# A change to a kernel

A Trainium2 kernel in raw Bass. Each change is traced through the code before it is run; then its result is given, and at the end why.

## The inputs

From the reference program:

~~~python
kernel_name = 'mk_seq_postln_d1_jaxref_r4_6ea376'
~~~

The reference program's inputs, by name, type and shape:

~~~text
L0_attn_x: float32 [1, 4096, 256]
L0_attn_Wqkv_w: float32 [256, 256]
L0_attn_Wqkv_b: float32 [256]
L0_attn_U: float32 [16, 32]
L0_attn_Wo_w: float32 [256, 256]
L0_ffn_w1_w: float32 [1024, 256]
L0_ffn_w1_s: float32 [1024]
L0_ffn_w2_w: float32 [1024, 256]
L0_ffn_w2_s: float32 [1024]
L0_ffn_h1_w: float32 [1024, 1024]
L0_ffn_h1_s: float32 [1024]
L0_ffn_h2_w: float32 [1024, 1024]
L0_ffn_h2_s: float32 [1024]
L0_ffn_w3_w: float32 [256, 1024]
L0_ffn_w3_s: float32 [256]
~~~

## The kernel

This version passes the check below. Parts that the changes do not touch are left out, as marked.

~~~python
import itertools
from contextlib import ExitStack
import numpy as np
import concourse.bass as bass
from concourse import mybir
F32, F32R, BF16, I32 = mybir.dt.float32, mybir.dt.float32r, mybir.dt.bfloat16, mybir.dt.int32
ALU = mybir.AluOpType
ACT = mybir.ActivationFunctionType
AX = mybir.AxisListType
P = 128
N, D, H = 4096, 256, 16
DK = D // H
HALF = DK // 2
NT = N // P
QW = 512
NQ = N // QW
TQ = QW // P
HT = NT // H
KT = N // P
DC = D // P
HID = 1024
HC = HID // P
VW = 32
BL = 4
NBLK = H // BL
KQ = 8
KEYS = KQ * P
QPB = KT // KQ
PAIRS = 2 * KT
NB_ALL = NQ * NBLK
SLOTS = 3
RING = 6
ROUND = 1.5 * 2.0 ** 23
EPS = 1e-5
YS = 2
XB, FB = 3, 4
WCHUNKS = (2 * DC * HID + 2 * HC * HID + HC * D) // QW
SUM_LOW, SUM_HIGH = 1e-26, 1e37
SHIFT = 0.04
WPIECES = [2 * DC * HID // QW, HC * HID // QW, HC * HID // QW, HC * D // QW]
XT, PR, KT_, KG, KN, KM, QT_, QN, WS, WT = "XT", "PR", "KT", "KG", "KN", "KM", "QT", "QN", "WS", "WT"
BEFORE = [(XT, 0, 0), (PR, 0, 0), (PR, 1, 0), (XT, 0, 1), (PR, 0, 1), (PR, 1, 1), (KT_, 0, 0), (KT_, 1, 0), (KG, 0, 0),
          (KG, 1, 0), (KN, 0, 0), (QT_, 0, 0), (QT_, 1, 0), (QN, 0, 0), (KT_, 0, 1), (KT_, 1, 1), (KG, 0, 1), (KG, 1, 1),
# ... lines 44 to 50 stand in the diff
            assert _u + KT * (_g - 2) not in SETUP_AT
            SETUP_AT[_u + KT * (_g - 2)] = (_what, _i, _g)
AFTER = {(PR, 1, 0): [("keys", 0)], (PR, 1, 1): [("queries", 0)], (KT_, 1, 0): [("keys", 1)],
         (KG, 0, 1): [("quantise", 2)], (PR, 1, 2): [("queries", 1)], (QT_, 1, 1): [("queries", 2)]}
for _g in range(2, NQ):
    AFTER[QT_, 1, _g] = [("keys", _g)]
    if _g > 2:
        AFTER[PR, 1, _g] = [("queries", _g)]
    if _g < NQ - 1:
        AFTER[KG, 1, _g] = [("quantise", _g + 1)]
# ... lines 61 to 70 stand in the diff
    for _u, _at in LATE_AT.items():
        if KT * _b + _u not in LATE_NUMBER:
            continue
        for _what, (_v, _place) in zip((0, 1, "sums"), _at):
            PLACES.setdefault((KT * _b + _v, _place), []).append((_what, KT * _b + _u))
ACT_PAIRS = [(_u, _s) for _u in range(NB_ALL * KT) for _s in range(1 if _u in LATE_NUMBER else 2)]
IN_UNIT = {}
for _p, (_u, _s) in enumerate(ACT_PAIRS):
    IN_UNIT.setdefault(_u, []).append(_p)
IN_RING = list(itertools.accumulate((int(_u not in LATE_NUMBER) for _u in range(NB_ALL * KT)), initial=0))
CHECK_UNITS = [KT * _b + _u for _b in range(1, 6) for _u in (3, 5, 10, 11, 13, 18, 20, 22, 23, 25)][:WCHUNKS]
PIECES = 4
PLACED_FROM = 205
FIRST_Y, FIRST_O, FIRST_X, FIRST_W = 6, (9, 12), (18, 21), 24
FIRST_LOAD = KT * (NB_ALL - 1) - 20
ROOT_BITS = 1597463007.0
POW2 = (-1.2068495750427246, 28.587703704833984, 353.92730712890625, 0.006471000611782074, -0.0013276472454890609,
        -1.2902637720108032)
LOG2E = 1.4426950408889634
TO_WHOLE = ROUND + 127.0
class Steps:
    def __init__(self, eng, sem, base=0):
        self.eng, self.sem, self.base, self.n = eng, sem, base, 0
    def did(self, ins):
        ins.then_inc(self.sem, 1)
        self.n += 1
    def settle(self):
        self.eng.wait_ge(self.sem, self.base + self.n)
def postln_block(nc, a, out):
    ctx = ExitStack()
    with ctx:
        def sb(name, shape, dt):
            return ctx.enter_context(nc.sbuf_tensor(name, shape, dt))
        def sem(name):
            return ctx.enter_context(nc.semaphore(name))
        KSD = nc.dram_tensor("KSD", (H, 2 * DK + 1, N), F32).ap()
        QSD = nc.dram_tensor("QSD", (H, 2 * DK + 2, N), F32).ap()
        ident = sb("ident", [P, P], F32)
        identb = sb("identb", [P, P], BF16)
        sgn = sb("sgn", [P, 2, DC, D], BF16)
        alpha = sb("alpha", [P, 2, D], F32)
        s3 = sb("s3", [P, D], F32)
        s12 = sb("s12", [P, 4, HC], F32)
        mx = sb("mx", [P, 2, 3, TQ], F32)
        ma = sb("ma", [P, 3, TQ], F32)
        qTb = sb("qTb", [P, TQ * DC, P], BF16)
        sm = sb("sm", [P, 8, H], F32)
        st = sb("st", [P, 2, TQ, 6], F32)
        mv = sb("mv", [P, 2, TQ, 2], F32)
        rs = sb("rs", [P, 2, 2, TQ], F32)
        yq = sb("yq", [P, TQ, D], F32)
        same = sb("same", [P, QW], F32)
        flag = sb("flag", [1, 2], I32)
        epsc = sb("epsc", [P, 1], F32)
        def scope(*shapes):
            with ExitStack() as life:
                return [life.enter_context(nc.sbuf_tensor(*shape)) for shape in shapes]
        def weight_tiles(life, exact):
            dt, tag = (F32R, "r") if exact else (F32, "f")
            return [life.enter_context(nc.sbuf_tensor(name + tag, shape, dt)) for name, shape in (
                ("w12", [P, 2, DC, HID]), ("wh1", [P, HC, HID]), ("wh2", [P, HC, HID]), ("w3", [P, HC, D]))]
        def mlp_memory(exact, weights):
            dt, tag, parts = (F32R, "r", 2) if exact else (F32, "f", 1)
            xb, yb, qb2, SL, hf, a, b, x1 = scope(
                ("xb" + tag, [P, XB * TQ, D], F32),
                ("yb" + tag, [P, TQ * D], F32),
                ("qb2" + tag, [P, TQ, D], BF16),
                ("SL" + tag, [P, 2, QW], F32),
                ("hf" + tag, [P, FB, QW], F32),
                ("hidden_a" + tag, [P, parts, HC, QW], dt),
                ("hidden_b" + tag, [P, parts, HC, QW], dt), ("x1T" + tag, [P, parts, DC, QW], dt))
            w12, h1, h2, w3 = weights
            return xb, yb, qb2, SL, hf, w12, [h1, h2], w3, [a, b], x1
        mlp = {}
        with ExitStack() as life:
            _, EXP = scope(("below_EXP", [P, (2 * DC + HC) * HID], F32), ("EXP", [P, 8, 2 * QW], F32))
# ... lines 147 to 156 stand in the diff
                ("LS", [P, NB_ALL, H], F32),
                ("rl", [P, H], F32),
                ("first_y", [P, TQ * D], F32),
                ("first_x", [P, TQ, D], F32))
            mlp[True] = mlp_memory(True, weights)
            first_x1T = mlp[True][9]
            first_qb = first_y[:, 0:TQ * D // 2].bitcast(BF16).rearrange("p (i d) -> p i d", d=D)
            MK, MQ, mrow = scope(("MK", [P, N], F32R), ("MQ", [P, N], F32R), ("mrow", [P, 2, P], F32R))
        with ExitStack() as life:
            mlp[False] = mlp_memory(False, weight_tiles(life, False))
        (TD, TP, xg, xq, qb, rq, rk, rkT, sqq, sqk, qhl, khl, sqr, kcr, rotq, rotk, bias, UTt, gblk, gblk_1, ones, nbk,
         kmp) = scope(
            ("TD", [P, 4 * QW], F32), ("TP", [P, 4 * QW], F32),
            ("xg", [P, 2, TQ, D], F32), ("xq", [P, TQ, D], F32), ("qb", [P, TQ, D], BF16),
            ("rq", [P, TQ, H, DK], F32), ("rk", [P, TQ, H, DK], F32), ("rkT", [P, 2, QW], F32),
            ("sqq", [P, 2, QW], F32R), ("sqk", [P, 2, QW], F32R),
            ("qhl", [P, 2, 2, QW], F32R), ("khl", [P, 2, 2, QW], F32R),
            ("sqr", [H, QW], F32R), ("kcr", [H, KEYS], F32R),
            ("rotq", [P, 2, NT, HALF], F32), ("rotk", [P, 2, HT * H * HALF], F32), ("bias", [P, D], F32),
            ("UTt", [2 * DK, P], F32), ("gblk", [P, P], F32), ("gblk_1", [P, P], F32), ("ones", [P, KEYS], F32),
            ("nbk", [P, 2, H], F32R), ("kmp", [H, 4 * H], F32))
        PS = ctx.enter_context(nc.psum_tensor("PS", [P, 8, QW], F32))
        ACC, MISC = PS[:, 6, :], PS[:, 7, :]
        MISCB = MISC.bitcast(BF16).rearrange("p (a b) -> p a b", b=P)
        SGNB = PS[:, 4, :].bitcast(BF16).rearrange("p (a b) -> p a b", b=P)
        flat = yq[:, :, :].rearrange("p i d -> p (i d)")
        W = [w.rearrange("p (c d) -> p c d", d=D) for w in (TD[:, 0:512], flat[:, 0:512])]
        WA = [w.rearrange("p (c d) -> p c d", d=D) for w in (TD[:, 512:1024], flat[:, 512:1024])]
        WB = [w.rearrange("p (c d) -> p c d", d=D) for w in (TP[:, 0:512], same[:, :])]
        WSG = [w.bitcast(BF16).rearrange("p (c d) -> p c d", d=D) for w in (TP[:, 512:768], accS[:, 0:256])]
        khl_1 = [w.bitcast(F32R).rearrange("p (i k) -> p i k", k=QW) for w in (
            first_y[:, :], first_x[:, :, :].rearrange("p i d -> p (i d)"))]
        khl_0 = [khl[:, p, :, :] for p in range(2)]
        qhl_0 = [qhl[:, p, :, :] for p in range(2)]
        wc = [yq[:, :, :].rearrange("p i d -> p (i d)")[:, k * QW:(k + 1) * QW] for k in range(2)]
        wc16 = accS[:, 0:QW // 2].bitcast(BF16)
        wp = [w[:, k * QW:(k + 1) * QW] for w in (first_y[:, :], first_x[:, :, :].rearrange("p i d -> p (i d)")) for k in range(2)]
        consts_in, tables_in, weights_in, x_in = (sem("consts_in"), sem("tables_in"), [sem(f"weights_in{k}") for k in range(2)],
                                                  [sem(f"x_in{k}") for k in range(2)])
        dve_set, pe_set, pool_set, dve_o = sem("dve_set"), sem("pe_set"), sem("pool_set"), sem("dve_o")
        dve_p, dve_c = sem("dve_p"), sem("dve_c")
        x_used, q_ready, proj_saved, qT_saved = sem("x_used"), sem("q_ready"), sem("proj_saved"), sem("qT_saved")
        rq_ready, rk_ready, rk_saved = sem("rq_ready"), sem("rk_ready"), sem("rk_saved")
        setup_full, setup_read = sem("setup_full"), sem("setup_read")
        q_high, k_high, q_abs, k_abs = sem("q_high"), sem("k_high"), sem("q_abs"), sem("k_abs")
        consts_ready, dve_s = sem("consts_ready"), sem("dve_s")
        q_stored, q_first, consts_first = sem("q_stored"), sem("q_first"), [sem(f"consts_first{k}") for k in range(2)]
        k_first = [sem(f"k_first{k}") for k in range(2)]
        q_out, k_out = [sem(f"q_out{g}") for g in range(NQ)], [sem(f"k_out{g}") for g in range(NQ)]
        consts_out = [sem(f"consts_out{b}") for b in range(NBLK)]
        k_loaded, attended = sem("k_loaded"), sem("attended")
        y_back, x_back = sem("y_back"), sem("x_back")
        w_in = {e: [sem(f"w_in{k}_{e}") for k in range(4)] for e in (True, False)}
        w_count = {True: [16 * n for n in WPIECES], False: [16] * 4}
        wc_in, dve_w, weights_checked = [sem(f"wc_in{k}") for k in range(PIECES)], sem("dve_w"), sem("weights_checked")
# ... lines 212 to 217 stand in the diff
            for name in ("k_in", "q_in", "y_out"):
                at[name] = [sem(f"{name}{k}_{tag}") for k in range(2)]
            at["rows"] = rows
            return at
        def wait_alone(eng, *waits):
            waits = [(sem, value if isinstance(value, int) else eng.to_reg(value)) for sem, value in waits]
            eng.wait_ge(consts_in, 16)
            for sem, value in waits:
                eng.wait_ge(sem, value)
        first, again = attempt("first", 3 * DK + 1), attempt("again", 3 * DK + 2)
        sums_checked, sums_T, flag_ready = sem("sums_checked"), sem("sums_T"), sem("flag_ready")
        least_weight, weights_T, exact_ready = sem("least_weight"), sem("weights_T"), sem("exact_ready")
        fy_in, fx_in, fy_ready, fyT_ready, fyT_saved = (sem("fy_in"), sem("fx_in"), sem("fy_ready"), sem("fyT_ready"),
                                                        sem("fyT_saved"))
        fo_ready, fo_read, fx1_ready, fx1T_ready, fx1T_split, dve_a = (
            sem("fo_ready"), sem("fo_read"), sem("fx1_ready"), sem("fx1T_ready"), sem("fx1T_split"), sem("dve_a"))
        m_in, m_done = sem("m_in"), sem("m_done")
        half_ready = [sem(f"half_ready{k}") for k in range(2)]
        half_used = [sem(f"half_used{k}") for k in range(2)]
        negmax_ready, negmaxT_ready, mrow_high, mrow_ready, mrow_out = (
            sem("negmax_ready"), sem("negmaxT_ready"), sem("mrow_high"), sem("mrow_ready"), sem("mrow_out"))
        final_ready, tile_ready, tile_final = sem("final_ready"), sem("tile_ready"), sem("tile_final")
        y_ready, yT_ready, yT_saved, o_ready = sem("y_ready"), sem("yT_ready"), sem("yT_saved"), sem("o_ready")
        var_ready, std_ready, x1_ready = sem("var_ready"), sem("std_ready"), sem("x1_ready")
        x1T_ready, x1T_saved = sem("x1T_ready"), sem("x1T_saved")
        l_ready = [sem(f"layer{k + 1}_ready") for k in range(4)]
        l_saved = [sem(f"layer{k + 1}_saved") for k in range(4)]
        l_read = [sem(f"layer{k + 1}_read") for k in range(3)]
        silu_saved, x1_split, dve_f = sem("silu_saved"), sem("x1_split"), sem("dve_f")
        oproj_bank = PS[:, 5:7, :].rearrange("p a (b d) -> p (a b) d", d=D)
        x1T_bank = PS[:, 5:7, :].rearrange("p a (b t) -> p (a b) t", t=P)
        out_bank = PS[:, 4:4 + TQ, 0:D]
        def maxima(v, s, m):
            s.did(v.tensor_scalar(m[:, 0, :], m[:, 0, :], 1e-6, None, ALU.max))
            s.settle()
            s.did(v.reciprocal(m[:, 1, :], m[:, 0, :]))
            s.did(v.tensor_scalar(m[:, 2, :], m[:, 0, :], 1.0 / 7.0, None, ALU.mult))
            s.settle()
# ... lines 256 to 259 left out
        def keys_in(at, n0, q):
            b, k = divmod(q, QPB)
            if at is first:
                return b * 128 + (64 if k < 2 else 128) + 32 * (b // NQ) - 64 * (q % 2 == 0)
            return n0 * (QPB * 32) + (q // 2 + 1) * 64
        def scores_pe(pe, at, n0, pair):
            unit, s = divmod(pair, 2)
            b, kt = divmod(unit, KT)
            q, k = divmod(b * KT + kt, KQ)
            if s == 0 and k == 0:
                pe.wait_ge(at["k_in"][q % 2], keys_in(at, n0, q))
            if s == 0 and kt == 0:
                pe.wait_ge(at["q_in"][b % 2], n0 * 32 + (b // 2 + 1) * 64)
            for e in range(2):
                r = slice(64 * e, 64 * e + at["rows"])
                ins = pe.matmul(PS[:, 2 * (pair % SLOTS) + e, :], KSL[r, q % 2, s, k * P:(k + 1) * P],
                                QSL[r, b % 2, s, :], start=True, stop=True, tile_position=(64 * e, 0))
            ins.then_inc(at["scores_ready"], 1)
        def sums_pe(pe, at, unit, hb):
            kt = unit % KT
            c, u = divmod(kt, HT)
            for i in range(BL):
                h = hb * BL + i
                ins = pe.matmul(ACC[i * VW:i * VW + DK + 1, :], V17[:, HT * h + u, c, :],
                                PB[:, (2 * unit + i // 2) % RING, (i % 2) * QW:(i % 2 + 1) * QW],
                                start=kt == 0, stop=kt == KT - 1, tile_position=(0, i * VW))
            ins.then_inc(at["probs_free"], 1)
        def attend_pe(pe, at, n0, blocks, one):
# ... lines 288 to 290 left out
            for unit in range(units):
# ... lines 292 to 295 left out
                b = unit // KT
                if unit % KT == 0:
                    pe.wait_ge(at["acc_saved"], n0 + (b + 1 + one))
                sums_pe(pe, at, unit, b % NBLK)
        def attend_act(act, at, n0, blocks, one):
            for pair in range(2 * blocks * KT):
                act.wait_ge(at["scores_ready"], n0 * PAIRS + (pair + 1 + one))
                if pair >= RING or one:
                    act.wait_ge(at["probs_free"], n0 * KT + (max(0, (pair - RING) // 2 + 1) + one))
                slot = 2 * (pair % SLOTS)
                act.activation(PB[:, pair % RING, :], PS[:, slot:slot + 2, :].rearrange("p a b -> p (a b)"),
                               ACT.Exp).then_inc(at["probs_ready"], 1)
        def attend_dve(v, at, n0, blocks, one):
            sums = accS[:, :].rearrange("p (b f) -> p b f", f=VW)
            for b in range(blocks):
                s = Steps(v, at["dve_step"], n0 * 2 + (2 * b + 2 * one))
                v.wait_ge(at["probs_free"], n0 * KT + (b * KT + KT + one))
                if b > 0 or one:
                    v.wait_ge(at["y_ready"], n0 + (b + one))
                v.transpose(accS[:, :], ACC).then_inc(at["acc_saved"], 1)
                v.wait_ge(at["acc_saved"], n0 + (b + 2 + one))
                s.did(v.reciprocal(rl[:, :], sums[:, :, DK]))
                s.did(v.tensor_copy(LS[:, bass.ds(n0 + b, 1), :].rearrange("p a i -> p (a i)"), sums[:, :, DK]))
                s.settle()
                if b >= YS or one:
                    v.wait_ge(at["y_out"][b % YS], n0 * 8 + (b // YS * 16 + one))
                v.tensor_tensor(Y[:, b % YS, :, :], sums[:, :, 0:DK], rl[:, :].unsqueeze(2).to_broadcast([P, H, DK]),
                                ALU.mult).then_inc(at["y_ready"], 1)
        y_rows = a["y"].rearrange("(n r) (q c) -> n (r q) c", n=NB_ALL, c=H * DK)
        def load_keys(sp, at, q, hb):
            k = q % QPB
            ks = KSD.rearrange("(s e) r k -> e r s k", e=2)
            for e in range(2):
                for r0, r1, to in ((0, 2 * DK, 0), (DK, 2 * DK, 2 * DK)):
                    sp.dma_start(KSL[64 * e + to:64 * e + to + r1 - r0, q % 2, :, :].bitcast(F32),
                                 ks[e, r0:r1, 2 * hb:2 * hb + 2, k * KEYS:(k + 1) * KEYS]).then_inc(at["k_in"][q % 2], 16)
        def load_first_keys(eng, s):
            for e in range(2):
# ... lines 334 to 339 stand in the diff
                sp.dma_start(KSL[64 * e + 3 * DK:64 * e + 3 * DK + 1, q % 2, :, :].bitcast(F32),
                             ks[e, 2 * DK:2 * DK + 1, 2 * hb:2 * hb + 2, 0:KEYS]).then_inc(came, 16)
        def load_queries(sp, at, b, hb, j, came=None):
            qs = QSD.rearrange("(s e) r k -> e r s k", e=2)
            for e in range(2):
                for r0, r1, to in ((0, DK, 0), (0, at["rows"] - DK, DK)):
                    sp.dma_start(QSL[64 * e + to:64 * e + to + r1 - r0, b % 2, :, :].bitcast(F32),
                                 qs[e, r0:r1, 2 * hb:2 * hb + 2, bass.ds(j * QW, QW)]).then_inc(came or at["q_in"][b % 2], 16)
        def attend_sp(sp, at, n0, j0, blocks, one):
            def spill(b):
                sp_wait(at["y_ready"], n0 + (b + 1 + one))
                row = y_rows[bass.ds(n0 + b, 1)].rearrange("a p c -> (a p) c") if one else y_rows[b]
                sp.dma_start(row, Y[:, b % YS, :, :].rearrange("p h f -> p (h f)")).then_inc(at["y_out"][b % YS], 16)
            def sp_wait(semaphore, value):
                if one:
                    wait_alone(sp, (semaphore, value))
                else:
                    sp.wait_ge(semaphore, value)
            if one:
                sp_wait(at["scores_ready"], n0 * PAIRS + one)
            load_queries(sp, at, 0, 0, j0)
            for q in range(blocks * QPB):
                if q >= 2:
                    sp_wait(at["scores_ready"], n0 * PAIRS + ((q - 1) * 2 * KQ + one))
                load_keys(sp, at, q, q // QPB % NBLK)
                b = q // QPB
                if q % QPB == 1:
                    if b > 0:
                        spill(b - 1)
                    if b + 1 < blocks:
                        load_queries(sp, at, b + 1, (b + 1) % NBLK, j0 + (b + 1) // NBLK)
            spill(blocks - 1)
        BANKS = (7, 0, 1, 2, 3, 4, 5)
        bank_number = {use: BANKS[use % len(BANKS)] if use < len(BEFORE) else 7 for use in USE.values()}
        O_MEANS, O_SIGNS = 4, 11
        S_MEANS, S_SIGNS = 4, 10
        bank_before = {use: max([k for k in range(use) if bank_number[k] == bank_number[use]], default=-1)
                       for use in USE.values()}
        def means_pe(pe, k, total, rows):
            pe.matmul(total, ones[:, 0:P], sm[:, 0, k * DC:(k + 1) * DC], start=True, stop=True)
            for c in range(DC):
                ins = pe.matmul(rows[:, c * P:(c + 1) * P], ones[:, 0:P], accS[:, c * P:(c + 1) * P], start=True, stop=True)
# ... lines 382 to 387 left out
        def sums_dve(v, s, k):
# ... lines 389 to 393 left out
            for c in range(DC):
                s.did(v.tensor_scalar(accS[:, c * P:(c + 1) * P], ident[:, :], sm[:, 1, k * DC + c:k * DC + c + 1], None,
# ... lines 396 to 406 left out
        def setup_pe(pe, what, i, g):
# ... lines 408 to 411 left out
            if what == WS:
                pe.wait_ge(dve_o, O_MEANS)
                ins = means_pe(pe, 1, bank[:, 0:DC], bank[:, D:2 * D])
            if what == WT:
# ... lines 416 to 429 left out
            elif what in (KT_, QT_):
# ... lines 431 to 438 left out
            elif what in (KN, QN):
# ... lines 440 to 451 left out
        def keys_stored(eng, g):
            if g < 2:
                eng.wait_ge(k_first[g], 64)
            eng.wait_ge(k_out[g], 128)
        def stored_before(eng, what, g):
            if what == KG:
                if g > 1:
                    keys_stored(eng, g - 1 if g > 2 else 0)
            else:
                queries_stored(eng, g - 1)
        def setup_act(act, what, i, g):
            use = USE[what, i, g]
            bank = PS[:, bank_number[use], :]
            if what in (XT, KT_, KG, QT_):
# ... lines 466 to 484 left out
            if what == QT_ and i == 1:
                act.wait_ge(q_high, 2 * g + 2)
                if g:
                    act.wait_ge(setup_full, USE[QN, 0, g - 1] + 1)
# ... lines 489 to 504 left out
        def rotate_queries(v, s, g):
            t = [TD[:, k * QW:(k + 1) * QW].rearrange("p (i h f) -> p i h f", i=TQ, f=HALF) for k in range(4)]
            src = V17[:, g * TQ:(g + 1) * TQ, :, 0:DK]
# ... lines 508 to 514 left out
            if g:
                v.wait_ge(setup_full, USE[QT_, 1, g - 1] + 1)
# ... lines 517 to 520 left out
        def rotate_keys(v, s, g):
# ... lines 522 to 525 left out
            src = keys_of(V17[:, g * TQ:(g + 1) * TQ, :, 0:DK])
# ... lines 527 to 536 left out
        def setup_dve(v, s, what, i, g):
# ... lines 538 to 553 left out
            elif what == PR:
# ... lines 555 to 560 left out
                if i == 1:
                    v.wait_ge(setup_read, use + 1)
                    v.tensor_tensor(V17[:, g * TQ:(g + 1) * TQ, :, 0:DK], xq[:, :, :].rearrange("p i (c f) -> p i c f", f=DK),
# ... lines 564 to 577 left out
            elif what in (KG, QT_):
# ... lines 579 to 587 left out
                if not before and i == 1:
                    sq, there, total = (sqk, k_abs, KN) if what == KG else (sqq, q_abs, QN)
# ... lines 590 to 592 left out
            elif what == QN:
# ... lines 594 to 601 left out
            elif what == KM:
# ... lines 603 to 605 left out
                if g > 1:
                    v.wait_ge(consts_out[g // 2 - 1], 16)
                v.tensor_scalar(kcr[:, :], ones[0:H, :], kmp[:, H:H + 1], -SHIFT, ALU.mult, ALU.mult).then_inc(consts_ready, 1)
            elif what == WS:
# ... lines 610 to 617 left out
            elif what == WT:
# ... lines 619 to 630 left out
        def store_keys(eng, g, p, halves=(0, 1)):
            for half in halves:
                for u in range(2):
                    eng.dma_start(KSD[2 * g + u, (1 - p) * DK:(2 - p) * DK, half * (N // 2):(half + 1) * (N // 2)].rearrange(
                        "f (c k) -> c f k", c=8), parts_of(KG, g)[p][:, half, u * 256:(u + 1) * 256].bitcast(F32)).then_inc(k_out[g], 16)
        def store_quarter(eng, g, p, q):
            for u in range(2):
                eng.dma_start(KSD[2 * g + u, (1 - p) * DK:(2 - p) * DK, q * KEYS:(q + 1) * KEYS].rearrange(
# ... lines 639 to 649 left out
        def store_setup(sp, what, i, g):
# ... lines 651 to 657 left out
            if what == QT_ and i == 1:
                sp.wait_ge(setup_read, USE[QT_, 1, g] + 1)
                for p in range(2):
                    store_queries(sp, g, p)
            if what == QN:
                sp.wait_ge(setup_read, USE[QN, 0, g] + 1)
                sp.dma_start(QSD[:, 2 * DK:2 * DK + 1, g * QW:(g + 1) * QW].rearrange("h a k -> (h a) k"),
                             sqr[:, :].bitcast(F32)).then_inc(q_out[g] if g else q_stored, 16)
            if what == KM:
                b = g // 2
                if b == 0:
                    return
                sp.wait_ge(consts_ready, b + 1)
                store_consts(sp, b)
        def store_consts(eng, b):
            eng.dma_start(KSD[BL * b:BL * b + BL, 2 * DK:2 * DK + 1, 0:KEYS].rearrange("h a k -> (h a) k"),
                          kcr[BL * b:BL * b + BL, :].bitcast(F32)).then_inc(consts_out[b], 16)
        x_rows = a["x"].rearrange("(t p) d -> p t d", p=P)
        def load_x(sp, g):
            sp.dma_start(xg[:, g % 2, :, :], x_rows[:, g * TQ:(g + 1) * TQ, :]).then_inc(x_in[g % 2], 16)
        def first_scores_pe(pe, at, pair):
            unit, s = ACT_PAIRS[pair]
            b, kt = divmod(unit, KT)
            q, k = divmod(unit, KQ)
            if s == 0 and k == 0:
                if q == 0:
                    pe.wait_ge(k_loaded, 128)
                else:
                    pe.wait_ge(at["k_in"][q % 2], keys_in(at, 0, q))
                if q < 2:
                    pe.wait_ge(consts_first[q], 64)
            if unit == 0 and s == 0:
                pe.wait_ge(q_first, 64)
            elif s == 0 and kt == 0:
                pe.wait_ge(at["q_in"][b % 2], (b // 2 + b % 2) * 64)
            for e in range(2):
                r = slice(64 * e, 64 * e + at["rows"])
                ins = pe.matmul(PS[:, 2 * (pair % SLOTS) + e, :], KSL[r, q % 2, s, k * P:(k + 1) * P],
                                QSL[r, b % 2, s, :], start=True, stop=True, tile_position=(64 * e, 0))
            ins.then_inc(at["scores_ready"], 1)
# ... lines 698 to 712 stand in the diff
            c, u = divmod(kt, HT)
            if unit in LATE_NUMBER:
                pe.wait_ge(poly_ready, LATE_NUMBER[unit] + 1)
            pe.wait_ge(at["probs_ready"], IN_UNIT[unit][-1] + 1)
            for i in range(BL):
                h = hb * BL + i
                if unit in LATE_NUMBER:
                    probs = (late_act, late_dve)[i // 2][LATE_NUMBER[unit] % 2]
                else:
                    probs = PB[:, (2 * IN_RING[unit] + i // 2) % RING, :]
                ins = pe.matmul(ACC[i * VW:i * VW + DK + 1, :], V17[:, HT * h + u, c, :],
                                probs[:, (i % 2) * QW:(i % 2 + 1) * QW],
                                start=kt == 0, stop=kt == KT - 1, tile_position=(0, i * VW))
            ins.then_inc(late_free if unit in LATE_NUMBER else at["probs_free"], 1)
        def first_pe(pe, at):
            def place(unit, n):
                for what, late in PLACES.get((unit, n), []):
                    if what == "sums":
                        first_sums_pe(pe, at, late)
                    else:
                        late_scores_pe(pe, at, late, what)
            pe.wait_ge(setup_read, len(BEFORE))
            for pair in range(SLOTS):
                first_scores_pe(pe, at, pair)
            visits = {FIRST_Y: ("Y", 0)}
            for k in range(2):
                visits[FIRST_O[k]], visits[FIRST_X[k]] = ("O", k), ("X", k)
            for unit in range(NB_ALL * KT):
                place(unit, 0)
                for pair in IN_UNIT[unit]:
                    if pair + SLOTS < len(ACT_PAIRS):
                        pe.wait_ge(at["probs_ready"], pair + 1)
                        first_scores_pe(pe, at, pair + SLOTS)
                    if pair == IN_UNIT[unit][0]:
                        place(unit, 1)
                if unit in SETUP_AT:
                    setup_pe(pe, *SETUP_AT[unit])
                n = unit - KT * (NB_ALL - 1)
                if n == FIRST_Y:
                    pe.wait_ge(poly_read, 2 * len(LATE))
                if n in visits:
                    first_chunk_pe(pe, *visits[n], 0)
                if n == FIRST_W:
                    pe.wait_ge(fx1T_split, 2)
                    pe.wait_ge(least_weight, 1)
                    pe.transpose(MISC[0:1, 0:P], sm[:, 5, 1:2], ident[:, :]).then_inc(weights_T, 1)
# ... lines 759 to 764 left out
        def first_act(act, at):
            for pair, (unit, s) in enumerate(ACT_PAIRS):
                act.wait_ge(at["scores_ready"], pair + 1)
                if unit in LATE_NUMBER:
                    if LATE_NUMBER[unit] == 0:
                        setup_left(act)
                    if LATE_NUMBER[unit] >= 2:
                        act.wait_ge(late_free, LATE_NUMBER[unit] - 1)
                    probs = late_act[LATE_NUMBER[unit] % 2]
                else:
# ... lines 775 to 777 left out
                    probs = PB[:, n % RING, :]
# ... lines 779 to 781 left out
        def late_head_dve(v, k, e):
            v.wait_ge(poly_scores, 2 * k + e + 1)
            v.tensor_scalar(ey[k % 2][:, e * QW:(e + 1) * QW], MISC, LOG2E, -126.0, ALU.mult, ALU.max).then_inc(poly_read, 1)
        def exponentials_dve(v, s, unit):
# ... lines 786 to 802 left out
            if k + 1 < len(LATE):
# ... lines 804 to 806 left out
            if k >= 2:
                v.wait_ge(late_free, k - 1)
# ... lines 809 to 820 left out
        def setup_left(eng):
# ... lines 822 to 824 left out
            eng.wait_ge(consts_out[NBLK - 1], 16)
        def first_dve(v, s, at):
            e, c, f = Steps(v, dve_e), Steps(v, dve_w), Steps(v, dve_f)
            for unit in range(NB_ALL * KT):
                if unit in SETUP_AT:
                    setup_dve(v, s, *SETUP_AT[unit])
# ... lines 831 to 833 left out
                if unit in CHECK_UNITS:
                    check_dve(v, c, CHECK_UNITS.index(unit))
# ... lines 836 to 848 left out
                if n == FIRST_W:
                    v.wait_ge(weights_T, 1)
                    f.did(v.tensor_reduce(sm[0:1, 6, 1:2], MISC[0:1, 0:P], AX.X, ALU.min))
                    f.settle()
                    v.tensor_scalar(flag[:, 1:2], sm[0:1, 6, 1:2], -1.0, 1.0, ALU.mult, ALU.add).then_inc(exact_ready, 1)
                    assert f.n == FIRST_STEPS, f.n
                if unit % KT == KT - 1:
                    block_dve(v, at, unit // KT)
        def check_sums_dve(v):
            s = Steps(v, dve_c)
            sums = LS[:, 0:NB_ALL - 1, :].rearrange("p n h -> p (n h)")
            okay = accS[:, 0:(NB_ALL - 1) * H]
# ... lines 861 to 875 left out
        def first_chunk_sp(sp):
            for s in range(4):
                sp.dma_start(first_y[s * VW:(s + 1) * VW, :].rearrange("p (h f) -> p h f", h=H),
                             y_v[0, s]).then_inc(fy_in, 16)
            for s in range(4):
                sp.dma_start(first_x[s * VW:(s + 1) * VW, :, :], x_v[0, s]).then_inc(fx_in, 16)
        def first_chunk_pe(pe, what, k, r):
            if what == "Y":
# ... lines 884 to 888 left out
            elif what == "O":
# ... lines 890 to 892 left out
                for i in range(2):
                    for c in range(DC):
                        ins = pe.matmul(MISC[:, i * D:(i + 1) * D], qTb[:, (2 * k + i) * DC + c, :], sgn[:, 1, c, :],
                                        start=c == 0, stop=c == DC - 1)
                ins.then_inc(fo_ready, 1)
            else:
# ... lines 899 to 901 left out
                for i in range(TQ):
                    ins = pe.transpose(MISC[:, i * P:(i + 1) * P], yq[:, i, k * P:(k + 1) * P], ident[:, :])
                ins.then_inc(fx1T_ready, 1)
        def first_chunk_y_dve(v, s, r):
            yv = first_y[:, :].rearrange("p (h i f) -> p i h f", h=H, i=TQ)
# ... lines 907 to 919 left out
        def first_chunk_o_dve(v, s, k, r):
            v.wait_ge(fo_ready, 2 * r + k + 1)
            for i in range(2):
                ins = v.scalar_tensor_tensor(yq[:, 2 * k + i, :], MISC[:, i * D:(i + 1) * D],
# ... lines 924 to 929 left out
            s.did(v.tensor_tensor(yq[:, :, :], yq[:, :, :], first_x[:, :, :], ALU.add))
# ... lines 931 to 956 left out
        def first_chunk_x_dve(v, s, k, r):
            v.wait_ge(fx1T_ready, 2 * r + k + 1)
            s.did(v.tensor_copy(first_x1T[:, 0, k, :], MISC))
            s.settle()
            v.tensor_tensor(first_x1T[:, 1, k, :], MISC, first_x1T[:, 0, k, :].bitcast(F32),
                            ALU.subtract).then_inc(fx1T_split, 1)
            v.wait_ge(fx1T_split, 2 * r + k + 1)
        def first_chunk_again_pe(pe):
            for what, k in (("Y", 0), ("O", 0), ("O", 1), ("X", 0), ("X", 1)):
                first_chunk_pe(pe, what, k, 1)
            pe.wait_ge(fx1T_split, 4)
        def first_chunk_again_dve(v):
            s = Steps(v, dve_a)
            first_chunk_y_dve(v, s, 1)
            first_chunk_yT_dve(v, 1)
            for k in range(2):
                first_chunk_o_dve(v, s, k, 1)
            for k in range(2):
                first_chunk_x_dve(v, s, k, 1)
        def block_dve(v, at, b):
            sums = accS[:, :].rearrange("p (b f) -> p b f", f=VW)
            s = Steps(v, at["dve_step"], 2 * b)
            v.wait_ge(at["probs_free"], IN_RING[KT * b + KT])
            late = len([u for u in LATE if u < KT * b + KT])
            if late:
                v.wait_ge(late_free, late)
            if b > 0:
                v.wait_ge(at["y_ready"], b)
            v.transpose(accS[:, :], ACC).then_inc(at["acc_saved"], 1)
            v.wait_ge(at["acc_saved"], b + 2)
            if b == NB_ALL - 1:
                okay = sm[:, 7, :]
                s.did(v.tensor_scalar(okay, sums[:, :, DK], SUM_LOW, sm[:, 5, 2:3], ALU.is_ge, ALU.mult))
                s.settle()
                s.did(v.scalar_tensor_tensor(okay, sums[:, :, DK], SUM_HIGH, okay, ALU.is_le, ALU.mult))
                s.settle()
                v.tensor_reduce(sm[:, 5, 0:1], okay, AX.X, ALU.min).then_inc(sums_checked, 1)
            s.did(v.reciprocal(rl[:, :], sums[:, :, DK]))
            s.did(v.tensor_copy(LS[:, b, :], sums[:, :, DK]))
            s.settle()
            if b >= YS:
                v.wait_ge(at["y_out"][b % YS], b // YS * 16)
            v.tensor_tensor(Y[:, b % YS, :, :], sums[:, :, 0:DK], rl[:, :].unsqueeze(2).to_broadcast([P, H, DK]),
# ... lines 1000 to 1008 stand in the diff
                    store_setup(sp, *SETUP_AT[unit - 1])
                if unit % KQ == KQ - 2 and unit // KQ + 2 < NB_ALL * QPB:
                    q = unit // KQ + 2
                    b = q // QPB
                    others = b > 0 and b % NQ == 0
                    if q == 2:
                        keys_stored(sp, 1)
                    if others and q % QPB == 0:
                        for g in (2 * (b // NQ), 2 * (b // NQ) + 1):
                            keys_stored(sp, g)
                        sp.wait_ge(consts_out[b // NQ], 16)
                    scored(sp, at, q - 1)
                    load_keys(sp, at, q, b // NQ)
                    if others and q % QPB < 2:
                        load_consts(sp, q, b // NQ, at["k_in"][q % 2])
                if unit == FIRST_LOAD:
                    b = NQ * (NBLK - 1)
# ... lines 1026 to 1031 stand in the diff
                    load_queries(sp, at, b + 1, (b + 1) // NQ, (b + 1) % NQ)
                if unit % KT == 3 and b > 0:
                    spill_first(sp, at, b - 1)
            spill_first(sp, at, NB_ALL - 1)
        def spill_first(sp, at, b):
            sp.wait_ge(at["y_ready"], b + 1)
            sp.dma_start(y_rows[b % NQ * NBLK + b // NQ], Y[:, b % YS, :, :].rearrange("p h f -> p (h f)")).then_inc(at["y_out"][b % YS], 16)
        rowmax = accS[:, 0:2 * NT].rearrange("p (t k) -> p t k", k=2)
        negmax = accS[:, 2 * NT:3 * NT]
        halves = [PS[:, 4 * k:4 * k + 4, :].rearrange("p a b -> p (a b)") for k in range(2)]
        def maxima_sp(sp):
            with sp.Fori(0, H) as h:
                wait_alone(sp, (m_done, h + 1))
                ks = KSD[bass.ds(h, 1)].rearrange("a r k -> (a r) k")
                qs = QSD[bass.ds(h, 1)].rearrange("a r k -> (a r) k")
                sp.dma_start(MK[0:2 * DK, :].bitcast(F32), ks[0:2 * DK, :]).then_inc(m_in, 16)
                sp.dma_start(MK[2 * DK:3 * DK, :].bitcast(F32), ks[DK:2 * DK, :]).then_inc(m_in, 16)
                sp.dma_start(MQ[0:DK, :].bitcast(F32), qs[0:DK, :]).then_inc(m_in, 16)
                sp.dma_start(MQ[DK:3 * DK, :].bitcast(F32), qs[0:2 * DK, :]).then_inc(m_in, 16)
                wait_alone(sp, (mrow_ready, h + 2))
                for r in range(2):
                    sp.dma_start(qs[2 * DK + r:2 * DK + r + 1, :].rearrange("a (t p) -> (a t) p", p=P),
                                 mrow[0:NT, r, :].bitcast(F32)).then_inc(mrow_out, 16)
                wait_alone(sp, (mrow_out, h * 32 + 33))
        def maxima_pe(pe):
            pe.nop().then_inc(m_done, 1)
            for k in range(2):
                pe.nop().then_inc(half_used[k], 1)
            with pe.Fori(0, H) as h:
                pe.wait_ge(m_in, h * 64 + 64)
                pe.wait_ge(mrow_ready, h + 1)
                for t in range(NT):
                    for k in range(2):
                        pe.wait_ge(half_used[k], h * NT + (t + 1))
                        for i in range(4):
                            ins = pe.matmul(halves[k][:, i * QW:(i + 1) * QW], MQ[0:3 * DK, t * P:(t + 1) * P],
                                            MK[0:3 * DK, (4 * k + i) * QW:(4 * k + i + 1) * QW], start=True, stop=True)
                        ins.then_inc(half_ready[k], 1)
                pe.wait_ge(negmax_ready, h + 1)
# ... lines 1071 to 1163 left out
        def feed_pe(pe, exact):
# ... lines 1165 to 1227 left out
            def last_layer4(g):
                order = list(itertools.product(range(TQ), range(HC)))
# ... lines 1230 to 1317 left out
        def feed_dve(v, exact):
# ... lines 1319 to 1446 left out
            with v.Fori(1, NQ - 1) as g:
                k = body(g, True, False, (g - 1) * K + n)
                assert k == K, k
            n += (NQ - 2) * K
            n += body(NQ - 1, False, False, n)
        def first_consts(eng, q):
            for h in range(BL):
                s, e = divmod(h, 2)
                eng.dma_start(KSL[64 * e + 3 * DK:64 * e + 3 * DK + 1, q, s, :].bitcast(F32),
                              kcr[h:h + 1, :].bitcast(F32)).then_inc(consts_first[q], 16)
        @block.sync
        def _(sp):
# ... lines 1459 to 1471 left out
            sp.wait_ge(setup_read, USE[QT_, 0, 0] + 1)
            store_queries(sp, 0, 1, first_heads)
            store_setup(sp, QN, 0, 0)
# ... lines 1475 to 1481 left out
            sp.wait_ge(setup_read, USE[QT_, 1, 0] + 1)
# ... lines 1483 to 1502 left out
            def again_sp(sp):
# ... lines 1504 to 1507 left out
                with sp.Fori(0, NQ) as j:
                    attend_sp(sp, again, j * NBLK, j, NBLK, 1)
# ... lines 1510 to 1515 left out
        def _(pool):
            pool.memset(ones[:, :], 1.0).then_inc(pool_set, 1)
            pool.memset(nbk[:, :, :].bitcast(F32), 0.0).then_inc(pool_set, 1)
            pool.memset(V17[:, :, :, DK:DK + 1], 1.0).then_inc(pool_set, 1)
# ... lines 1520 to 1525 left out
            keys_stored(pool, 1)
# ... lines 1527 to 1533 left out
            for late in (False, True):
                if late:
                    pool.wait_ge(late_free, len(LATE))
# ... lines 1537 to 1548 left out
        def _(pe):
# ... lines 1550 to 1562 left out
            def again_pe(pe):
# ... lines 1564 to 1566 left out
                with pe.Fori(0, NQ) as j:
                    attend_pe(pe, again, j * NBLK, NBLK, 1)
                first_chunk_again_pe(pe)
            pe.wait_ge(sums_checked, 1)
            pe.transpose(MISC[0:1, 0:P], sm[:, 5, 0:1], ident[:, :]).then_inc(sums_T, 1)
            then_mlp(pe, feed_pe, again_pe)
        @block.scalar
        def _(act):
# ... lines 1575 to 1588 left out
            def again_act(act):
                act.nop().then_inc(again["probs_ready"], 1)
                with act.Fori(0, NQ) as j:
                    attend_act(act, again, j * NBLK, NBLK, 1)
            then_mlp(act, feed_act, again_act)
        @block.vector
        def _(v):
# ... lines 1596 to 1600 left out
            assert at_first.n == S_MEANS
# ... lines 1602 to 1604 left out
            assert at_first.n == S_SIGNS
# ... lines 1606 to 1624 left out
            v.tensor_reduce(sm[0:1, 6, 0:1], MISC[0:1, 0:P], AX.X, ALU.min).then_inc(sums_checked, 1)
# ... lines 1626 to 1630 left out
            def again_dve(v):
                maxima_dve(v)
                for e in range(2):
                    v.memset(KSL[64 * e + 32:64 * e + 64, :, :, :].bitcast(F32), 1.0).then_inc(again["dve_step"], 1)
# ... lines 1635 to 1639 left out
                with v.Fori(0, NQ) as j:
                    attend_dve(v, again, j * NBLK, NBLK, 1)
# ... lines 1642 to 1684 left out
~~~

## The check

Each version is built for the chip and then run in the instruction-level simulator with its race detector on. The run must end, and the outputs must be finite and agree with the reference within bounds. A version can fail by a data race, a semaphore race, a deadlock, NaN or inf, wrong values, a read of memory that it has not written, or a refusal by the build. The simulator fills memory that was never written with NaN and refuses most reads of bytes that still belong to an earlier tile.

## Change 1, to the kernel above

~~~diff
--- before.py
+++ after.py
@@ -44,7 +44,7 @@
           (KN, 0, 1), (KM, 0, 1), (XT, 0, 2), (PR, 0, 2), (PR, 1, 2)]
 VISITS = ((XT, 0, 2), (PR, 0, 4), (PR, 1, 6), (QT_, 0, 12), (QT_, 1, 14), (QN, 0, 17), (KT_, 0, 19), (KT_, 1, 21),
           (KG, 0, 24), (KG, 1, 26), (KN, 0, 29), (KM, 0, 33))
-SETUP_AT = {6: (QT_, 0, 1), 8: (QT_, 1, 1), 10: (QN, 0, 1), 13: (WS, 0, 0), 18: (WT, 0, 0)}
+SETUP_AT = {3: (QT_, 0, 1), 5: (QT_, 1, 1), 8: (QN, 0, 1), 11: (WS, 0, 0), 16: (WT, 0, 0)}
 for _g in range(2, NQ):
     for _what, _i, _u in VISITS:
         if (_what, _i, _g) not in BEFORE and (_what != KM or _g % 2):
@@ -61,10 +61,14 @@
 AFTER[QN, 0, 1] = [("means", 0)]
 USE = {_v: _k for _k, _v in enumerate(BEFORE + [SETUP_AT[_u] for _u in sorted(SETUP_AT)])}
 assert len(USE) == len(BEFORE) + len(SETUP_AT)
-LATE_AT = {7: ((-3, 1), (-1, 1), (7, 3)), 13: ((3, 1), (6, 0), (13, 3)), 19: ((11, 0), (12, 0), (19, 3)),
-           23: ((15, 0), (18, 0), (24, 3)), 31: ((21, 0), (23, 2), (31, 3))}
+LATE_AT = {7: ((-7, 1), (0, 2), (7, 3)), 13: ((3, 1), (6, 0), (13, 3)), 19: ((8, 1), (11, 2), (19, 3)),
+           25: ((14, 1), (17, 1), (25, 3)), 31: ((20, 0), (23, 0), (31, 3))}
+LATE_KT = sorted(LATE_AT)
+LATE_STEP = LATE_KT[1] - LATE_KT[0]
+assert LATE_KT == list(range(LATE_KT[0], KT, LATE_STEP))
 LATE_BLOCKS = range(6, NB_ALL - 1)
 LATE = [KT * _b + _u for _b in LATE_BLOCKS for _u in LATE_AT if _b > 6 or _u > 13]
+LATE_LOADS = [KT * 6 + 2, KT * 7 + 5] + [KT * (NQ * _hb - 4) + 5 for _hb in range(2, NBLK)]
 LATE_NUMBER = {_u: _k for _k, _u in enumerate(LATE)}
 PLACES = {}
 for _b in LATE_BLOCKS:
@@ -147,10 +151,11 @@
             late_act, late_dve = [EXP[:, k, :] for k in (0, 1)], [EXP[:, k, :] for k in (2, 3)]
             ey, et, ee = [EXP[:, k, :] for k in (4, 5)], EXP[:, 6, :], EXP[:, 7, :]
             weights = weight_tiles(life, True)
-            PB, KSL, QSL, V17, accS, Y, LS, rl, first_y, first_x = scope(
+            PB, KSL, QSL, KLL, V17, accS, Y, LS, rl, first_y, first_x = scope(
                 ("PB", [P, RING, 2 * QW], F32),
                 ("KSL", [P, 2, 2, KEYS], F32R),
                 ("QSL", [P, 2, 2, QW], F32R),
+                ("KLL", [P, 2, len(LATE_KT), P], F32R),
                 ("V17", [P, NT, H, DK + 1], F32),
                 ("accS", [P, QW], F32),
                 ("Y", [P, YS, H, DK], F32),
@@ -212,6 +217,7 @@
         stored = sem("stored")
         poly_scores, poly_read, poly_ready, late_free, dve_e = (sem("poly_scores"), sem("poly_read"), sem("poly_ready"),
                                                                 sem("late_free"), sem("dve_e"))
+        late_in = sem("late_in")
         def attempt(tag, rows):
             at = {name: sem(f"{name}_{tag}") for name in (
                 "scores_ready", "probs_ready", "probs_free", "acc_saved", "y_ready", "dve_step")}
@@ -334,6 +340,14 @@
                 for r0, r1, to in ((0, 2 * DK, 0), (DK, 2 * DK, 2 * DK)):
                     eng.dma_start(KSL[64 * e + to:64 * e + to + r1 - r0, 0, s, :].bitcast(F32),
                                   KSD[2 * s + e, r0:r1, 0:KEYS]).then_inc(k_loaded, 16)
+        def load_late_keys(sp, hb):
+            ks = KSD.rearrange("(s e) r (u k) -> e r s u k", e=2, k=P)
+            for e in range(2):
+                for r0, r1, to in ((0, 2 * DK, 0), (DK, 2 * DK, 2 * DK)):
+                    sp.dma_start(KLL[64 * e + to:64 * e + to + r1 - r0, hb % 2, :, :].bitcast(F32),
+                                 ks[e, r0:r1, 2 * hb + 1, LATE_KT[0]::LATE_STEP, :]).then_inc(late_in, 16)
+                sp.dma_start(KLL[64 * e + 3 * DK:64 * e + 3 * DK + 1, hb % 2, :, :].bitcast(F32),
+                             ks[e, 2 * DK:2 * DK + 1, 2 * hb + 1, 0:len(LATE_KT), :]).then_inc(late_in, 16)
         def load_consts(sp, q, hb, came):
             ks = KSD.rearrange("(s e) r k -> e r s k", e=2)
             for e in range(2):
@@ -698,15 +712,15 @@
         def late_scores_pe(pe, at, unit, e):
             n = LATE_NUMBER[unit]
             b = unit // KT
-            q, k = divmod(unit, KQ)
-            pe.wait_ge(at["k_in"][q % 2], keys_in(at, 0, q))
+            hb = b // NQ
+            pe.wait_ge(late_in, 96 * hb + 96)
             pe.wait_ge(at["q_in"][b % 2], (b // 2 + b % 2) * 64)
             if n == 0 and e == 0:
                 pe.wait_ge(setup_read, len(USE))
             else:
                 pe.wait_ge(poly_read, 2 * n + e)
             r = slice(64 * e, 64 * e + at["rows"])
-            pe.matmul(MISC, KSL[r, q % 2, 1, k * P:(k + 1) * P], QSL[r, b % 2, 1, :], start=True, stop=True,
+            pe.matmul(MISC, KLL[r, hb % 2, LATE_KT.index(unit % KT), :], QSL[r, b % 2, 1, :], start=True, stop=True,
                       tile_position=(64 * e, 0)).then_inc(poly_scores, 1)
         def first_sums_pe(pe, at, unit):
             hb, kt = unit // KT // NQ, unit % KT
@@ -1000,9 +1014,6 @@
                             ALU.mult).then_inc(at["y_ready"], 1)
         def scored(sp, at, q):
             sp.wait_ge(at["scores_ready"], IN_UNIT[KQ * q - 1][-1] + 1)
-            n = 2 * len([u for u in LATE if u < KQ * q])
-            if n:
-                sp.wait_ge(poly_scores, n)
         def first_sp(sp, at):
             for unit in range(NB_ALL * KT):
                 if unit - 1 in SETUP_AT:
@@ -1026,6 +1037,14 @@
                     sp.wait_ge(at["y_out"][b % YS], 16 * (b // YS + 1))
                     first_chunk_sp(sp)
                 b = unit // KT
+                if unit in LATE_LOADS:
+                    hb = LATE_LOADS.index(unit)
+                    sp.wait_ge(consts_out[hb], 16)
+                    for g in range(NQ):
+                        keys_stored(sp, g)
+                    if hb > 1:
+                        sp.wait_ge(late_free, len([u for u in LATE if u < KT * NQ * (hb - 1)]))
+                    load_late_keys(sp, hb)
                 if unit % KT == 17 and b + 1 < NB_ALL:
                     if b + 1 < NQ:
                         sp.wait_ge(q_out[b + 1], 80)
~~~

### Trace

1. The hunks in order.
 - `SETUP_AT` moves QT_/QN of g=1 and WS/WT from 6,8,10,13,18 to 3,5,8,11,16, which renumbers `USE`.
 - `LATE_AT` moves the polynomial score placements (MISC, bank 7) and replaces late unit 23 with 25. `LATE_KT`, `LATE_STEP` and `LATE_LOADS` are new.
 - `KLL` [P,2,5,P] F32R enters the SBUF scope between QSL and V17.
 - Semaphore `late_in` is added.
 - `load_late_keys` adds six DMAs from KSD.
 - `late_scores_pe` reads KLL behind `late_in` and drops the `k_in` wait.
 - `scored` loses its `poly_scores` wait.
 - `first_sp` issues the late loads.

2. SETUP_AT keys. For g=2, XT and PR are already in BEFORE, so the loop adds 12,14,17,19,21,24,26,29. None equals 3,5,8,11 or 16, and g=3 starts at 34. The assert holds. The new order is WS(11), QT_0(12), QT_1(14), WT(16), QN(17). PE, DVE and the bank predecessors all take it from `USE` or unit order. `dve_o` for WS comes from "means", queued after QN of g=1: unit 8 before 11, the same distance of 3 as before. The DVE bodies of WS and WT are left out. The printed scratch for k=1 is yq, same and accS, while rotations use TD and TP. accS is next needed by `block_dve` at unit 31.

3. Can QT_ at unit 3 starve? Its input, `("queries", 1)`, hangs on (PR,1,2), which is in BEFORE. The store of g=0 is in the SP prologue, ahead of `first_sp`. SP stores at units 6 and 9 and loads queries for block 1 only at 17, after `q_out[1]` can reach 80. No cycle shows.

4. Late units. `range(7, 32, 6)` gives 7,13,19,25,31, so the assert holds. Block 6 keeps 19,25,31 and blocks 7 to 30 keep five each. The score order on PE is 25.1 (previous block) and 0.2 for 7; 3.1 and 6.0 for 13; 8.1 and 11.2 for 19; 14.1 and 17.1 for 25; 20.0 and 23.0 for 31. It is monotone, as `poly_read >= 2n+e` needs. Place 2 was already used by (23,2). Place 1 exists in late unit 25, whose single ACT pair is `IN_UNIT[unit][0]`.

5. Can (0,2) deadlock at a block boundary? Unit 7's second score waits for the DVE to read its first, issued at 25.1. The printed `if k + 1 < len(LATE)` in `exponentials_dve` points to a look-ahead, but the call sites are left out. Unit 31's sums sit at 31.3, before the new block, and need no late score placed after 25.1. `block_dve` of the old block can then finish. Unit 13's first score at 3.1 needs unit 7's second read, which follows the old block's `block_dve` and its `late_free` wait, meaning the sums through 31.3. Those are earlier in PE order. The printed lines close no cycle.

6. Queries for the score at 25.1. The wait is `q_in[b % 2]` for the next block. SP issues that load at unit 17, gated by `scored` at unit 14, which needs scores through unit 15 only. It arrives without PE passing 25.

7. KLL source. KSD viewed as (s e) r (u k) at s=2hb+1 gives head 4hb+2+e, the same heads as the former `KSL[..., 1, ...]`. `7::6` over 32 blocks of 128 keys gives five, matching destination [rows,5,128]. DK=16: rows 0:32, then 16:32 at 32:48, then the constant at 48. `rows` is 49, so every row read is written. The constant row is stored only for columns 0:1024; `0:5` blocks of 128 reads 640 of them, and kcr is one value along keys. The matmul index `LATE_KT.index(unit % KT)` picks the same block.

8. Is the constant of heads 0 to 3 ever in DRAM? `store_setup` returns for b == 0. Yet the passing KM at g=3 waits `consts_out[0]` for 16, and the only printed increment of that semaphore is `store_consts`, the DMA writing that row. The hb=0 call site is left out, but without it the old kernel would already hang. The wait before the load covers it.

9. `late_in`. Each load gives 2×3×16 = 96, and the waits are 96·hb+96. Loads fall at SP units 194, 229, 389 and 645. The first readers are PE units 200 (hb 0), 249 (hb 1), and the unit-25 visits of blocks 15 and 23. Can hb 1's increments satisfy the first wait for 96? Before 229, SP at 222 waits for scores through unit 223. PE issues those after its unit-200 wait, so 96 was already reached. Later loads are separated the same way.

10. KLL slot reuse. hb 2 overwrites slot 0 after `late_free` reaches 3+5 = 8, the sums of blocks 6 and 7. Each such sum follows its scores through `poly_ready`. hb 3 waits for every late unit below block 16. Loading at 389 and 645 needs nothing from later units. At 194 SP waits for `keys_stored` of g=7, whose KG visit is at 186, so PE stuck at 200 is not needed.

11. The removed `poly_scores` wait guarded KSL, which late matmuls no longer read. They still read QSL. Its overwrite at unit 17 of block b follows `spill_first(b-1)` at unit 3, waiting `y_ready`. `block_dve(b-1)` signals that after `late_free` for that block. In addition, the Trainium skill (TensorE: Matmul & The Clock Gate) says matmuls start and complete in program order, so `scores_ready` also covers the earlier late scores. Closed twice.

12. Space, in bytes. Weights 90112; the scope is now 24576+16384+8192+5120+34816+2048+2048+2048+64+4096+4096 = 103488; persistent tiles about 15196. Total 208796. The exact MLP layout is larger: 90112+104448+15196 = 209756. The Trainium skill (SBUF — State Buffer) gives about 208 KiB usable, 212992. It fits.

13. Shifted aliases. From PB's base, `x1Tr` sits at 96256–104448. V17 now ends at 89088, accS 91136, Y 93184, LS 95232, rl 95296, first_y 99392, first_x 103488. `first_x1T` is written in block 31 while LS, Y and rl live, but they end 960 bytes below it. It now covers most of first_y as well as first_x. first_y's contents feed the Y transposes; the X writes wait `fx1T_ready`, issued after Y and O on PE. first_x was consumed by the add into yq. The `again` path runs after the flag and has its own attempt, and MK/MQ/mrow end at 33792, below KLL. hidden_a and hidden_b span KLL, V17 and LS, but belong to the later MLP. Setup tiles total 84864, below 90112, so they miss KLL.

14. Operands. KLL is F32R filled through `.bitcast(F32)` by DMA, as KSL is. K=49 at partitions 0 or 64 matches `tile_position`. Output stays in one bank. The first late score still waits `setup_read` for all of `USE`, then `poly_read`, so bank 7 stays handed over.

15. Weighing. No fault follows from the printed lines. The riskiest new access is the KLL slot overwrite and read, closed by `late_free` and `late_in`; next is `first_x1T` over first_y, closed by `fx1T_ready`. The remaining doubt lies in the left-out WS/WT bodies, the place-2 call and the `PLACED_FROM` use. The forecast is a pass.

Verdict before the run: it passes the check (chance of passing: 80 in 100).

### Result

The version passed the check.

## Why change 1 passed

A near version deadlocked:

~~~text
DeadlockException: Deadlock detected!
simulate(): machine quiescent with 16 timeline(s) still parked — deadlock:
  Core 0: SP waits for an instruction of its own.
  The program has branches, so an instruction said to be still to come may never run.
  Core 0: SP is stuck at I-317 (EventSemaphore, just before kernel.py:347): k_out6 (Sem147) is 0 and must be >= 128. SP I-352 (DMACopy, kernel.py:6
~~~

From that version to this one:

~~~diff
--- before.py
+++ after.py
@@ -69,5 +69,5 @@
 LATE_BLOCKS = range(6, NB_ALL - 1)
 LATE = [KT * _b + _u for _b in LATE_BLOCKS for _u in LATE_AT if _b > 6 or _u > 13]
-LATE_LOADS = [KT * 6 + 5] + [KT * (NQ * _hb - 4) + 5 for _hb in range(1, NBLK)]
+LATE_LOADS = [KT * 6 + 2, KT * 7 + 5] + [KT * (NQ * _hb - 4) + 5 for _hb in range(2, NBLK)]
 LATE_NUMBER = {_u: _k for _k, _u in enumerate(LATE)}
 PLACES = {}
~~~

The easiest break was the wait inside the new load in `first_sp`. Before `load_late_keys(sp, hb)`, SP runs `keys_stored(sp, g)` for every g in 0..7, and SP itself issues stores that raise `k_out[g]`, through `store_setup(sp, *SETUP_AT[unit - 1])`. The load must therefore stand later in SP's program than the last such store.

The visits are at `_u + KT * (_g - 2)`. KG falls at units 152 and 154 for g=6, and at 184 and 186 for g=7, so SP reaches the last KG store at unit 187. The passing list puts hb 0 at 194 and hb 1 at 229, both later. PE first needs them at 200 and 249.

In the near version `LATE_LOADS` was 197, 133, 389, 645. Unit 133 carries hb 1. KG of g=5 (120, 122) is already past, but g=6 is still 19 units ahead. SP waits for `k_out6` to reach 128 with its own store behind that wait. The message says the same: `k_out6` is 0, must be >= 128, and "SP waits for an instruction of its own". The message places the wait just before kernel.py:347, which by the diff's numbering is the first `sp.dma_start` of `load_late_keys`. It does not say which of the four loads, but 133 is the only one before 187.

The rule comes from the code and the message: a queue that runs in order cannot wait for a DMA it issues later.

The trace in hindsight. The forecast was right. Step 10 decided it, with "at 194 SP waits for `keys_stored` of g=7, whose KG visit is at 186"; step 9 adds that the loads precede their first readers at 200 and 249. Step 10 argued about PE and did not say that SP issues the stores itself, yet the comparison of units is the right one. Steps 2, 5 and 8 rest partly on left-out lines: the WS and WT bodies, the look-ahead call sites, and the first `store_consts` call. The pass settles for the simulator the open doubts about those bodies, the place-2 call and `PLACED_FROM`. Whether a chip run agrees is not run.

To carry over. When a load that waits for stores is added to the queue that also issues those stores, compute for every index the unit of the last store and of the load, and check that each load comes later in that queue and still before its first reader.
